# A change to a kernel

A Trainium2 kernel in raw Bass. Each change is traced through the code before it is run; then its result is given, and at the end why.

## The inputs

From the reference program:

~~~python
kernel_name = 'mk_seq_postln_d1_jaxref_r4_80ed1f'
_drawn_inputs = setup_inputs
def setup_inputs(seed: int=0):
    np.random.seed(seed)
    _w = jnp.asarray
    def _L0_attn_setup():
        import jax, jax.numpy as jnp
        import numpy as np
        N_HEADS = 16
        WINDOW = 128
        EPS = 1e-06
        NEG_INF = -1e+30
        def _l2norm(t):
            n = jnp.sqrt(jnp.sum(t * t, axis=-1, keepdims=True))
            return t / jnp.maximum(n, EPS)
        key = jax.random.key(seed)
        ks = jax.random.split(key, 5)
        B, T, D = (2, 512, 256)
        scale = 1.0 / np.sqrt(D)
        return {'x': jax.random.normal(ks[0], (B, T, D), dtype=jnp.float32), 'Wq': jax.random.normal(ks[1], (D, D), dtype=jnp.float32) * scale, 'Wk': jax.random.normal(ks[2], (D, D), dtype=jnp.float32) * scale, 'Wv': jax.random.normal(ks[3], (D, D), dtype=jnp.float32) * scale, 'Wo': jax.random.normal(ks[4], (D, D), dtype=jnp.float32) * scale}
    _L0_attn_in = _L0_attn_setup()
    def _L0_ffn_setup():
        import jax, jax.numpy as jnp
        import numpy as np
        def _binarize(w):
            alpha = jax.lax.stop_gradient(jnp.mean(jnp.abs(w), axis=1, keepdims=True))
            bw = alpha * jnp.sign(w)
            return w + jax.lax.stop_gradient(bw - w)
        key = jax.random.key(seed)
        k1, k2, k3, k4, k5 = jax.random.split(key, 5)
        D, H = (256, 1024)
        x = jax.random.normal(k1, (64, 196, D), dtype=jnp.float32)
        w1 = jax.random.normal(k2, (H, D), dtype=jnp.float32) * 0.02
        b1 = jax.random.normal(k3, (H,), dtype=jnp.float32) * 0.02
        w2 = jax.random.normal(k4, (D, H), dtype=jnp.float32) * 0.02
        b2 = jax.random.normal(k5, (D,), dtype=jnp.float32) * 0.02
        return {'x': x, 'w1': w1, 'b1': b1, 'w2': w2, 'b2': b2}
    _L0_ffn_in = _L0_ffn_setup()
    _d = {'L0_attn_x': _L0_attn_in['x'], 'L0_attn_Wq': _L0_attn_in['Wq'], 'L0_attn_Wk': _L0_attn_in['Wk'], 'L0_attn_Wv': _L0_attn_in['Wv'], 'L0_attn_Wo': _L0_attn_in['Wo'], 'L0_ffn_w1': _L0_ffn_in['w1'], 'L0_ffn_b1': _L0_ffn_in['b1'], 'L0_ffn_w2': _L0_ffn_in['w2'], 'L0_ffn_b2': _L0_ffn_in['b2']}
    _x0 = _d['L0_attn_x']
    _d['L0_attn_x'] = jax.random.normal(jax.random.fold_in(jax.random.key(seed), 1), (1, 4096, 256), dtype=_x0.dtype)
    del _x0
    return _d
def setup_inputs(seed=0):
    import zlib
    import numpy as np
    out = dict(_drawn_inputs(seed))
    spreads = {}
    factors = {'L0_ffn_b1': 8.0, 'L0_ffn_b2': 2.923}
    for name, (base, spread) in spreads.items():
        noise = np.random.default_rng([zlib.crc32(name.encode()), seed]).standard_normal(out[name].shape)
        drawn = base * np.exp(spread * noise) if base else spread * noise
        out[name] = jnp.asarray(drawn.astype(out[name].dtype))
    for name, factor in factors.items():
        out[name] = (out[name] * factor).astype(out[name].dtype)
    return out
~~~

## The kernel

This version passes the check below. Parts that the changes do not touch are left out, as marked.

~~~python
import math
from contextlib import ExitStack
import numpy as np
import concourse.bass as bass
from concourse import mybir
F32 = mybir.dt.float32
F16 = mybir.dt.float16
I32 = mybir.dt.int32
ALU = mybir.AluOpType
ACT = mybir.ActivationFunctionType
AX = mybir.AxisListType
P = 128
D = 256
DC = D // P
T = 4096
NB = T // P
H = 16
HD = D // H
XS = 4
CH = 4
NC = H // CH
HID = 1024
HC = HID // P
GB = 4
NG = NB // GB
LATE = 7
Y_SCALE = 2.0 ** 11
# ... lines 28 to 36 left out
OWN_AT, NEAR_AT = (2, 3, 4, 5), (0, 1)
# ... lines 38 to 56 left out
    before = HIDDEN_BANKS + HIDDEN_BANKS[:at]
# ... lines 58 to 62 left out
def norm_base(i, next3):
    return (i + 3) * NORM_OPS if next3 else NB * NORM_OPS + (i - NB + 3) * (NORM_OPS - 1) - 1
def norm_columns(next3, ln):
    return slice(0 if next3 else 2 * H, 2 * H + 1 if ln else 2 * H)
def build(nc, x, xT, wqkvT, woT, w1, w1T, b1c, w2T, b2, out):
    with ExitStack() as ctx:
        def sb(name, shape, dt=F32):
            return ctx.enter_context(nc.sbuf_tensor(name, shape, dt))
# ... lines 71 to 81 left out
        bias1 = sb("bias1", [P, HC])
        bias2 = sb("bias2", [P, D])
        alpha1 = sb("alpha1", [P, HC])
        alpha2 = sb("alpha2", [P, D])
# ... lines 86 to 103 left out
        qkn = sb("qkn", [P, 2, 2 * D])
        parts = sb("parts", [P, 2, 2 * H, 4, HD], F16)
        qkT = sb("qkT", [P, 2 * (H // 2), XS, P], F16)
# ... lines 107 to 113 stand in the diff
        mv = sb("mv", [P, 2])
        yparts = sb("yparts", [P, 2, 2, DC, GB, P], F16)
        yT = sb("yT", [P, 2, 2, DC, GB, P], F16)
        mv_late = sb("mv_late", [P, LATE, 2])
        late_rstd, zvar, power = sb("late_rstd", [P, LATE]), sb("zvar", [P, LATE]), sb("power", [P, LATE])
        pad = sb("pad", [P, GB])
        resid4 = resid[:].rearrange("p n (k t) -> p n k t", k=DC)
# ... lines 121 to 127 stand in the diff
        h_unscale = sb("h_unscale", [P, 1])
        z = sb("z", [P, GB, D])
        resid_group = resid[:].rearrange("p (g b) d -> p g b d", b=GB)
# ... lines 131 to 134 left out
        shift = sb("shift", [P, 2 * GB])
        fifth_shift = sb("fifth_shift", [P, 2])
        eps = sb("eps", [P, 1])
# ... lines 138 to 143 stand in the diff
        def root_parts(i, next3):
# ... lines 145 to 151 stand in the diff
        first_resid = [sem("first_resid_pair"), sem("second_resid_pair")]
        w2_in, w1t_in, bias_in = sem("w2_in"), sem("w1t_in"), sem("bias_in")
        w1_in = sem("w1_in")
# ... lines 155 to 158 left out
        qkproj_done, sq_done, ss_done, newton, qkn_done = (
            sem(n) for n in ("qkproj_done", "sq_done", "ss_done", "newton", "qkn_done"))
# ... lines 161 to 163 left out
        v_done, v_ready = sem("v_done"), sem("v_ready")
        s_done, exp_done, cut_ready = sem("s_done"), sem("exp_done"), sem("cut_ready")
        pv_done, sums_turned = sem("pv_done"), sem("sums_turned")
        rden_done, onorm_done = sem("rden_done"), sem("onorm_done")
# ... lines 168 to 170 left out
        prep, w2_summed = sem("prep"), sem("w2_summed")
        sgn_ready, bias_ready, means_done = sem("sgn_ready"), sem("bias_ready"), sem("means_done")
        own_cut = sem("own_cut")
        abs_done = sem("abs_done")
        bound_done, bound_turned, bound_max_done, bound_all = (
            sem(n) for n in ("bound_done", "bound_turned", "bound_max_done", "bound_all"))
# ... lines 177 to 189 left out
        def _(sp):
# ... lines 191 to 234 left out
            for dst, src in ((bias1, b1c), (bias2, b2)):
                sp.dma_start(dst[:], src).then_inc(bias_in, 16)
# ... lines 237 to 282 left out
        def _(pe):
            def scores(i, c, par, slot, both):
# ... lines 285 to 292 left out
                count(pe, exp_done, taken)
                windows = ((0, P + P // 2), (P // 2, 2 * P)) if both else ((P, P + P // 2), (P, 2 * P))
                for t in range(2):
                    for hp in range(2):
                        row = slice(64 * hp, 64 * hp + 64)
                        queries = qkT[row, 2 * c + t]
                        for half, (first, last) in enumerate(windows):
# ... lines 300 to 304 left out
                                moving = queries.rearrange("p s q -> p (s q)")[:, at + first:at + last]
                            mm = nc.tensor.matmul(ps[keys, SC + 2 * (c % 2) + hp, 2 * P * t + first:2 * P * t + last],
# ... lines 307 to 316 stand in the diff
                        pe.wait_ge(cut_ready, (q + 1) * (NC // 2) + c // 2 + 1)
                    else:
                        pe.wait_ge(own_cut, c // 2 + 1)
                for n in range(2 if near else 1):
                    for m in range(CH):
                        if n == 0:
                            v, p = faded[:, 0, slot, CH * c + m, :], prob[:, OWN_AT[slot], CH * c + m, :]
                        else:
                            v, p = faded[:, 1, (slot + 1) % XS, CH * c + m, :], prob[:, NEAR_AT[(slot + 1) % 2], CH * c + m, :]
                        mm = nc.tensor.matmul(ps[32 * m:32 * m + HD + 1, OT, P * c:P * c + P], v, p,
                                              start=(n == 0), stop=(n == 1 or not near))
                if c == NC - 1:
                    mm.then_inc(pv_done, 1)
            def project_qk(n, slot):
                pe.wait_ge(x_in[slot], (n - slot) * (32 // XS) + 16)
                count(pe, qkn_done, n - 1)
                for k in range(DC):
                    mm = nc.tensor.matmul(ps[:, QK[slot % 2], :], xt[:, slot, k, :], wqkv[:, k, 0:2 * D],
                                          start=(k == 0), stop=(k == DC - 1))
                mm.then_inc(qkproj_done, 1)
            def project_v(n, slot):
                count(pe, v_ready, n)
                if not isinstance(n, int) or 2 <= n < NB - 1:
                    pe.wait_ge(newton, norm_base(n - 2, True) + NORM_OPS)
                count(pe, onorm_done, n - 3)
                for k in range(DC):
                    mm = nc.tensor.matmul(ps[:, VO, 0:D], xt[:, slot, k, :], wqkv[:, k, 2 * D:3 * D],
                                          start=(k == 0), stop=(k == DC - 1))
                mm.then_inc(v_done, 1)
            def project_out(q, par):
                pe.wait_ge(ot_ready, q + 1)
                pe.wait_ge(sums_turned, q + 2)
                for k in range(DC):
                    mm = nc.tensor.matmul(ps[:, OT, D * par:D * par + D], oT[:, par, k, :], wo[:, k, :],
                                          start=(k == 0), stop=(k == DC - 1))
                mm.then_inc(wo_done, 1)
            def project_late(q):
                pe.wait_ge(ot_ready, q + 1)
                pe.wait_ge(v_ready, NB)
                count(pe, resid_done, q if q > NB - 4 else 0)
                for k in range(DC):
                    mm = nc.tensor.matmul(ps[:, VO, D:2 * D], oT[:, q % 2, k, :], wo[:, k, :],
                                          start=(k == 0), stop=(k == DC - 1))
                mm.then_inc(wo_done, 1)
            def step(i, slot, out=True, pv=True, next1=True, next3=True, both=True, early=False,
                     amid=None, before_values=None, behind=None):
# ... lines 363 to 389 left out
            for k in range(DC):
                pe.wait_ge(wqk_in[k], 16)
                pe.wait_ge(x_in[0], 16)
                mm = nc.tensor.matmul(ps[:, QK[0], :], xt[:, 0, k, :], wqkv[:, k, 0:2 * D], start=(k == 0), stop=(k == DC - 1))
# ... lines 394 to 396 left out
            project_v(0, 0)
# ... lines 398 to 400 left out
            keep_warm(WARM_AGAIN, SC)
            step(0, 0, out=False, pv=False, both=False, early=True)
            step(1, 1, out=False, pv=False, behind=lambda: keep_warm(WARM_BETWEEN, OT))
# ... lines 404 to 406 left out
            with pe.Fori(0, (NB - 12) // XS) as t:
                for n in range(XS):
# ... lines 409 to 415 stand in the diff
                nc.tensor.matmul(bound_at, mean_ones[0:1, :], bound_max[:], start=True, stop=True).then_inc(bound_all, 1)
# ... lines 417 to 428 stand in the diff
                    used = FIRST_BANKS + HIDDEN_BANKS[HC:HC + k]
                    if bank in used:
                        pe.wait_ge(hlo_done, max(at for at, b in enumerate(used) if b == bank) + 1)
                    else:
                        pe.wait_ge(sums_turned, NB)
                else:
                    pe.wait_ge(hlo_done, n * HC + k - bank_age(par * HC + k) + 1)
                if k == 0:
                    pe.wait_ge(y_in[par], (n - par) * 8 + 16)
                for m, (a, c) in enumerate((a, c) for a in range(2) for c in range(DC)):
# ... lines 439 to 450 stand in the diff
                    count(pe, zscaled, g * GB + b - 1)
                if isinstance(g, int) and g == 0:
                    if b == 0:
                        pe.wait_ge(sgn_ready, 2 * GB)
# ... lines 455 to 457 left out
                for m, (a, k) in enumerate((a, k) for a in range(2) for k in range(HC)):
                    if b == 0 and a == 0:
                        pe.wait_ge(hhi_done, high_count(g, k))
                    if b == 0 and a == 1:
                        pe.wait_ge(hlo_done, g * HC + k + 1)
                    mm = nc.tensor.matmul(ps[:, banks[b], 0:D], hid[par][:, a, k, P * b:P * b + P], sgn2[:, k, :],
                                          start=(m == 0), stop=(m == 2 * HC - 1))
                mm.then_inc(ffn2_done, 1)
            def group_step(g, par):
                for b in range(GB):
                    hidden(g + 1, 2 * b, 1 - par)
                    hidden(g + 1, 2 * b + 1, 1 - par)
# ... lines 470 to 496 stand in the diff
            group_step(1, 1)
            with pe.Fori(0, (NG - 4) // 2) as t:
# ... lines 499 to 504 left out
            for n in range(2):
                for m, (a, k) in enumerate((a, k) for a in range(2) for k in range(HC)):
                    mm = nc.tensor.matmul(ps[:, LAST_HALVES[n], 0:P], hid[1][:, a, k, P * (GB - 1):P * GB],
                                          sgn2[:, k, P * n:P * n + P], start=(m == 0), stop=(m == 2 * HC - 1))
                mm.then_inc(ffn2_done, 1)
        @block.scalar
        def _(act):
            def squares(n, par):
                act.wait_ge(qkproj_done, n + 1)
                count(act, ss_done, n)
                nc.scalar.activation(sq[:], ps[:, QK[par], :], ACT.Square, scale=1.0 / QK_SCALE).then_inc(sq_done, 1)
# ... lines 516 to 537 left out
            def step(i, slot, next2=True, next3=True, ln=True, both=True, norm=True, high_first=False,
                     squares_first=False, doubled=True, before_rows=None, amid=None, tail=None):
                par = slot % 2
                own, near = OWN_AT[slot], NEAR_AT[par]
                at = slice(near, own + 1, own - near)
                def exps(c):
                    act.wait_ge(s_done, i * NC + c + 1)
# ... lines 545 to 547 left out
                    if both:
                        to = prob[:, at, CH * c:CH * c + CH, :].rearrange("p s h q -> p h s q")
                        scored = banks.rearrange("p b (t s q) -> p (b t) s q", t=2, s=2)
                    else:
                        to = prob[:, own, CH * c:CH * c + CH, :]
                        scored = banks.rearrange("p b (t q) -> p (b t) q", t=2)[:, :, P:2 * P]
                    nc.scalar.activation(to, scored, ACT.Exp, scale=QK_SCALE ** -2).then_inc(exp_done, 1)
# ... lines 555 to 576 left out
            def norm_of(i, next3, ln):
# ... lines 578 to 580 left out
                root(root_parts(i, next3)[0][:, cols], lnx[:, cols], rnorm[:, cols], newton, base, 1)
            def signs2(quarter):
                rows = slice(quarter * HC // GB, quarter * HC // GB + HC // GB)
                act.wait_ge(w2_in, 16)
                nc.scalar.activation(sgn2[:, rows, :], w2_t[:, rows, :], ACT.Sign).then_inc(sgn_ready, 1)
            def signs1(quarter):
                cols = slice(quarter * HID // GB, quarter * HID // GB + HID // GB)
                act.wait_ge(w1t_in, 16 * XS)
                nc.scalar.activation(sgn1[:, :, cols], w1_t[:, :, cols], ACT.Sign).then_inc(sgn_ready, 1)
# ... lines 590 to 594 left out
            squares(1, 1)
            high_halves(0, 0, first=True)
            norm_of(-2, True, False)
# ... lines 598 to 603 stand in the diff
            step(3, 3, ln=False, squares_first=True)
            with act.Fori(0, (NB - 12) // XS) as t:
                for n in range(XS):
                    step(t * XS + 4 + n, n)
            def high_y(n, b, par):
                act.wait_ge(y_done, n * GB + b + 1)
                count(act, y_in[par], (n - par) * 8)
                nc.scalar.activation(yparts[:, par, 0, :, b, :], resid4[:, n * GB + b, :, :], ACT.Copy).then_inc(yhi_done, 1)
            def gelu_of(n, k, par):
                act.wait_ge(h_done, n * HC + k + 1)
                bank = ps[:, hidden_bank(n, k, par), :]
                nc.scalar.activation(bank, bank, ACT.Gelu, bias=bias1[:, k:k + 1],
                                     scale=alpha1[:, k:k + 1]).then_inc(gelu_done, 1)
            def high_hidden(n, k, par):
                act.wait_ge(gelu_done, n * HC + k + 1)
                nc.scalar.activation(hid[par][:, 0, k, :], ps[:, hidden_bank(n, k, par), :], ACT.Copy,
                                     scale=h_scale[:]).then_inc(hhi_done, 1)
            def activate(n, par, nxt=True):
                if not isinstance(n, int) or n > 1:
                    act.wait_ge(ffn2_done, n * GB - GB)
                for b in range(GB):
                    pair = (2 * b, 2 * b + 1)
                    if nxt and b == 0:
                        high_y(n + 1, 0, 1 - par)
                        high_y(n + 1, 1, 1 - par)
                    for k in pair:
                        gelu_of(n, k, par)
                    for k in pair:
                        high_hidden(n, k, par)
                    if nxt and b == 0:
                        high_y(n + 1, 2, 1 - par)
                        high_y(n + 1, 3, 1 - par)
# ... lines 636 to 663 stand in the diff
            with act.Fori(0, (NG - 4) // 2) as t:
                for par in range(2):
                    activate(t * 2 + 2 + par, par)
            activate(NG - 2, 0)
            activate(NG - 1, 1, nxt=False)
            def end_rows(n, rows, shifts, scales):
                act.wait_ge(end_root, n + 1)
                for b, m in enumerate(rows):
# ... lines 672 to 678 left out
        def _(dve):
            def rsqrt_seed(s, half_, eps, op, done, scale=1.0):
                nc.vector.tensor_scalar(half_, s, eps, -0.5 / scale ** 2, op, ALU.mult).then_inc(done, 1)
            def rsqrt_round(half_, a, b, y, done, base):
                dve.wait_ge(done, base + 3)
                nc.vector.tensor_tensor(a, half_, y, ALU.mult).then_inc(done, 1)
                dve.wait_ge(done, base + 4)
                nc.vector.tensor_tensor(b, a, y, ALU.mult).then_inc(done, 1)
                dve.wait_ge(done, base + 5)
                nc.vector.scalar_tensor_tensor(out=y, in0=b, scalar=1.5, in1=y, op0=ALU.add,
                                               op1=ALU.mult).then_inc(done, 1)
            def turn_sums(q):
                dve.wait_ge(pv_done, q + 1)
# ... lines 692 to 698 stand in the diff
                count(dve, ot_ready, q)
                nc.vector.tensor_tensor(otok[:].rearrange("p b a d -> p a b d"),
                                        turned[:, :, 0:HD].rearrange("p (a b) d -> p a b d", a=2),
                                        to.rearrange("p (a b) -> p a b", a=2).unsqueeze(3).to_broadcast(
                                            [P, 2, H // 2, HD]),
                                        ALU.mult).then_inc(onorm_done, 1)
                dve.wait_ge(onorm_done, q + 1)
                count(dve, wo_done, q - 1)
                nc.vector.transpose(oT[:, par].rearrange("p k t -> p (k t)"),
                                    otok[:].rearrange("p b a d -> p (b a d)")).then_inc(ot_ready, 1)
            def outputs(q):
                turn_sums(q)
                scale_sums(q, q % 2)
            def add_output(q, par=0, late=False):
                if isinstance(q, int) and q == 0:
                    dve.wait_ge(first_resid[0], 16 * 2)
                dve.wait_ge(wo_done, q + 1)
                added = ps[:, VO, D:2 * D] if late else ps[:, OT, D * par:D * par + D]
                nc.vector.tensor_tensor(resid[:, q, :], resid[:, q, :], added, ALU.add).then_inc(resid_done, 1)
            def row_stats(n, to):
                dve.wait_ge(consts, 2)
                dve.wait_ge(resid_done, n + 1)
                count(dve, aggr_done, n)
                nc.vector.bn_stats(stats[:], resid[:, n, :]).then_inc(stats_done, 1)
                dve.wait_ge(consts, 2)
                dve.wait_ge(stats_done, n + 1)
                count(dve, y_done, n if to is mv else 0)
                nc.vector.bn_aggr(to[:], stats[:]).then_inc(aggr_done, 1)
# ... lines 727 to 737 left out
            def fade_values(n, slot):
                dve.wait_ge(v_done, n + 1)
                count(dve, pv_done, n - 3)
                v = ps[:, VO, 0:D].rearrange("p (h d) -> p h d", d=HD)
                nc.vector.tensor_tensor(faded[:, :, slot, :, 0:HD], v.unsqueeze(1).to_broadcast([P, 2, H, HD]),
                                        fade[:].unsqueeze(3).to_broadcast([P, 2, H, HD]), ALU.mult).then_inc(v_ready, 1)
            def sums_of(n):
# ... lines 745 to 747 left out
                nc.vector.tensor_reduce(ss[:], sq[:].rearrange("p (h d) -> p h d", d=HD), AX.X, ALU.add).then_inc(ss_done, 1)
            def seeds_of(n, ln):
                to = root_parts(n - 3, True)[0]
# ... lines 751 to 758 left out
            def round_of(i, next3, ln):
                cols = norm_columns(next3, ln)
                rsqrt_round(*(part[:, cols] for part in root_parts(i, next3)), rnorm[:, cols], newton, norm_base(i, next3))
            def normalise_rows(n, par):
                dve.wait_ge(newton, norm_base(n - 3, True) + NORM_OPS)
                count(dve, lo_done, n - 1)
                nc.vector.tensor_tensor(qkn[:, par, :].rearrange("p (h d) -> p h d", d=HD),
                                        ps[:, QK[par], :].rearrange("p (h d) -> p h d", d=HD),
                                        rnorm[:, 0:2 * H].unsqueeze(2).to_broadcast([P, 2 * H, HD]),
                                        ALU.mult).then_inc(qkn_done, 1)
            def y_row(n, next3):
                dve.wait_ge(consts, 2)
                dve.wait_ge(newton, norm_base(n + 4, next3) + NORM_OPS)
                nc.vector.tensor_scalar(resid[:, n, :], resid[:, n, :], mv[:, 0:1],
                                        rnorm[:, 2 * H:2 * H + 1], ALU.subtract, ALU.mult).then_inc(y_done, 1)
# ... lines 774 to 801 left out
            nc.vector.memset(ps[:, OT, :], 0.0).then_inc(consts, 1)
# ... lines 803 to 811 left out
            for n in range(2):
                nc.vector.tensor_scalar(fade_parts[:, n, :, :], slope_of[:], positions[:, n:n + 1], None,
                                        ALU.mult).then_inc(layout, 1)
            dve.wait_ge(fade_made, 1)
            nc.vector.tensor_tensor(fade[:], fade_parts[:, :, 0, :], fade_parts[:, :, 1, :], ALU.mult).then_inc(fade_made, 1)
# ... lines 817 to 820 left out
            def abs_w2(first, last):
                cols = slice(first, last)
                dve.wait_ge(w2_in, 16)
                nc.vector.tensor_reduce(w2_sum[:, cols], w2_t[:, :, cols].rearrange("p k d -> p d k"), AX.X, ALU.add,
                                        apply_absolute_value=True).then_inc(w2_summed, 1)
            def abs_w1(first, last):
                rows = slice(first, last)
                dve.wait_ge(w1_in, 16 * XS)
                nc.vector.tensor_reduce(alpha1[:, rows], w1_nat[:, rows, :], AX.X, ALU.add,
                                        apply_absolute_value=True).then_inc(abs_done, 1)
            def take_bound():
                dve.wait_ge(bound_turned, 1)
                nc.vector.tensor_reduce(bound_max[:], turned_at, AX.X, ALU.max).then_inc(bound_max_done, 1)
# ... lines 834 to 858 left out
            fade_values(2, 2)
            seeds_of(4, False)
            round_of(1, True, False)
            normalise_rows(4, 0)
            abs_w2(P, P + P // 2)
            sums_of(5)
            fade_values(3, 3)
            seeds_of(5, False)
            turn_sums(0)
            round_of(2, True, False)
            normalise_rows(5, 1)
            scale_sums(0, 0)
            sums_of(6)
            fade_values(4, 0)
            seeds_of(6, False)
            step(4, 0, prev_ln=False)
            dve.wait_ge(first_resid[1], 16 * 2)
# ... lines 876 to 926 stand in the diff
                nc.vector.scalar_tensor_tensor(out=hid[par][:, 1, k, :], in0=bank, scalar=h_scale[:],
                                               in1=hid[par][:, 0, k, :], op0=ALU.mult,
                                               op1=ALU.subtract).then_inc(hlo_done, 1)
            def scale_out(g, b, banks=ZBANKS):
                m = g * GB + b
                dve.wait_ge(ffn2_done, m + 1)
                if not isinstance(g, int) or g > 0:
                    dve.wait_ge(zsum, m - GB + 1)
                nc.vector.tensor_tensor(z[:, b, :], ps[:, banks[b], 0:D], alpha2[:], ALU.mult).then_inc(zscaled, 1)
            def statistics(g, b, par, stat=None):
# ... lines 937 to 939 left out
                if b == 0:
                    count(dve, z_ready, g * GB - GB - (2 if isinstance(g, int) and g == NG - 1 else 0))
# ... lines 942 to 947 left out
            def normalise(g, b, par):
# ... lines 949 to 952 left out
                nc.vector.tensor_scalar(resid[:, m, :], resid[:, m, :], zmv[:, par, b, 0:1], zrstd[:, par, b:b + 1],
                                        ALU.subtract, ALU.mult).then_inc(z_ready, 1)
            def late_row(b):
                dve.wait_ge(consts, 2)
                dve.wait_ge(late_rooted, 1)
                nc.vector.tensor_scalar(resid[:, NB - LATE + b, :], resid[:, NB - LATE + b, :], mv_late[:, b, 0:1],
                                        late_rstd[:, b:b + 1], ALU.subtract, ALU.mult).then_inc(y_done, 1)
# ... lines 960 to 968 left out
            def finish_group(g, par):
                for b in range(GB):
# ... lines 971 to 978 left out
                    elif b == 1:
                        if isinstance(g, int) and g == NG - 2:
                            dve.wait_ge(zrooted, NG - 2)
                            nc.vector.scalar_tensor_tensor(out=fifth_shift[:], in0=zmv[:, 1, 2:4, 0], scalar=-1.0,
                                                           in1=zrstd[:, 1, 2:4], op0=ALU.mult,
                                                           op1=ALU.mult).then_inc(end_root, 1)
# ... lines 985 to 991 left out
            def end_shift(n, mean, cols):
                dve.wait_ge(end_rooted, n + 1)
                nc.vector.scalar_tensor_tensor(out=shift[:, cols], in0=mean, scalar=-1.0, in1=rnorm[:, cols], op0=ALU.mult,
                                               op1=ALU.mult).then_inc(end_root, 1)
            def last_half(n):
# ... lines 997 to 999 left out
                nc.vector.tensor_tensor(z[:, GB - 1, cols], ps[:, LAST_HALVES[n], 0:P], alpha2[:, cols],
                                        ALU.mult).then_inc(zscaled, 1)
                dve.wait_ge(zscaled, NB + n)
                dve.wait_ge(yb_done, NB)
                nc.vector.tensor_tensor(resid[:, NB - 1, cols], z[:, GB - 1, cols], resid[:, NB - 1, cols],
                                        ALU.add).then_inc(zlast_sum, 1)
# ... lines 1006 to 1008 left out
            def finish_last():
# ... lines 1010 to 1026 left out
                nc.vector.bn_aggr(zmv[:, 1, GB - 1, :], last_stats[:]).then_inc(zaggr, 1)
                dve.wait_ge(end_rooted, 3)
                for b in (2, 3):
# ... lines 1030 to 1061 stand in the diff
            for g in range(1, NG - 2):
                finish_group(g, g % 2)
            finish_group(NG - 2, 0)
            finish_last()
        @block.gpsimd
        def _(pool):
            nc.gpsimd.iota(idx_i[:], pattern=[[0, 1]], base=0, channel_multiplier=1).then_inc(idx_made, 1)
            nc.gpsimd.memset(power[:], -0.5)
            nc.gpsimd.memset(pad[:], LN_EPS * Y_SCALE ** 2)
# ... lines 1071 to 1076 left out
            def cut_tile(i, pair, slot, near):
                chunks = pool.to_reg(i * NC + 2 * pair + 2)
                pool.wait_ge(id_zero, 2)
                pool.wait_ge(exp_done, chunks)
# ... lines 1081 to 1084 left out
            def cut_pair(i, pair, slot, both=True):
                own = cut_tile(i, pair, slot, 0)
                if both:
                    cut_tile(i, pair, slot, 1).then_inc(cut_ready, 1)
# ... lines 1089 to 1100 left out
            def step(i, slot, next2=True, both=True, low_at=1, behind=None):
                for pair in range(NC // 2):
                    if next2 and pair == low_at:
                        low_halves(i + 2, slot % 2)
                    cut_pair(i, pair, slot, both)
                if behind:
                    behind()
# ... lines 1108 to 1118 left out
            def low_y(n, b, par):
                m = n * GB + b
                blocks = m + 1
                pool.wait_ge(id_zero, 2)
                pool.wait_ge(yhi_done, blocks)
                nc.gpsimd.tensor_tensor(yparts[:, par, 1, :, b, :], resid4[:, m, :, :], yparts[:, par, 0, :, b, :],
                                        ALU.subtract).then_inc(ylo_done, 1)
            def add_b2(n, b):
# ... lines 1127 to 1130 left out
                nc.gpsimd.tensor_tensor(resid[:, m, :], resid[:, m, :], bias2[:], ALU.add).then_inc(yb_done, 1)
            def add_residual(g, b):
# ... lines 1133 to 1137 left out
                nc.gpsimd.tensor_tensor(resid[:, m, :], z[:, b, :], resid[:, m, :], ALU.add).then_inc(zsum, 1)
            def root(g, par):
# ... lines 1140 to 1142 left out
                nc.gpsimd.tensor_tensor(zvar[:, 0:GB], zmv[:, par, :, 1], pad[:, 0:GB], ALU.add).then_inc(padded, 1)
# ... lines 1144 to 1146 left out
            def late_root():
                pool.wait_ge(aggr_done, NB)
                nc.gpsimd.tensor_scalar(zvar[:], mv_late[:, :, 1], LN_EPS, Y_SCALE ** -2, ALU.add, ALU.mult).then_inc(padded, 1)
                pool.wait_ge(padded, 1)
                nc.gpsimd.tensor_tensor(late_rstd[:], zvar[:], power[:], ALU.pow).then_inc(late_rooted, 1)
            def end_root_of(n, summed, var, cols):
                blocks = cols.stop - cols.start
                pool.wait_ge(zaggr, summed)
                nc.gpsimd.tensor_tensor(zvar[:, 0:blocks], var, pad[:, 0:blocks], ALU.add).then_inc(padded, 1)
                pool.wait_ge(padded, NG + n)
                nc.gpsimd.tensor_tensor(rnorm[:, cols], zvar[:, 0:blocks], power[:, 0:blocks], ALU.pow).then_inc(end_rooted, 1)
            def group_step(g, par, nxt2=True):
                if nxt2:
                    for b in range(GB):
                        low_y(g + 2, b, par)
                for b in range(GB):
                    add_residual(g, b)
                    if b == 0:
                        if isinstance(g, int) and g == 0:
                            late_root()
                        else:
                            root(g - 1, 1 - par)
# ... lines 1169 to 1185 stand in the diff
                    add_b2(n, b)
            group_step(0, 0)
# ... lines 1188 to 1224 left out
~~~

## The check

Each version is built for the chip and then run in the instruction-level simulator with its race detector on. The run must end, and the outputs must be finite and agree with the reference within bounds. A version can fail by a data race, a semaphore race, a deadlock, NaN or inf, wrong values, a read of memory that it has not written, or a refusal by the build. The simulator fills memory that was never written with NaN and refuses most reads of bytes that still belong to an earlier tile.

## Change 1, to the kernel above

~~~diff
--- before.py
+++ after.py
@@ -107,7 +107,6 @@
         faded = sb("faded", [P, 2, XS, H, HD + 1])
         prob = sb("prob", [P, XS + 2, H, P])
         turned = sb("turned", [P, H, 2 * HD])
-        rden = sb("rden", [P, H])
         otok = sb("otok", [P, H // 2, 2, HD])
         oT = sb("oT", [P, 2, DC, P])
         stats = sb("stats", [P, 6])
@@ -121,7 +120,7 @@
         hid = [at.rearrange("p s n -> p (s n)").bitcast(F16).rearrange("p (a k n) -> p a k n", a=2, k=HC)
                for at in (w12[:], prob[:, NEAR_AT[0]:NEAR_AT[1] + 1].rearrange("p s h q -> p s (h q)"))]
         bound = sb("bound", [P, HC])
-        hpos = sb("hpos", [P, HC])
+        abs_bias = sb("abs_bias", [P, HC])
         bound1 = sb("bound1", [P, 1])
         bound_max = sb("bound_max", [1, 1])
         h_scale = sb("h_scale", [P, 1])
@@ -138,6 +137,7 @@
         ps = ctx.enter_context(nc.psum_tensor("ps", [P, 8, 512], F32))
         QK, VO, SC, OT = (0, 2), 1, 3, 7
         rden_in_psum = ps[:, VO, D + 192:D + 192 + H]
+        late_rden = ps[:, VO, 0:H]
         parts_in_psum = tuple(ps[:, VO, D + 64 * n:D + 64 * n + 2 * H + 1] for n in range(3))
         def in_psum(i, next3):
             return next3 and (not isinstance(i, int) or i >= 0)
@@ -145,7 +145,7 @@
             return parts_in_psum if in_psum(i, next3) else (half[:], nt_a[:], nt_b[:])
         ZBANKS, LAST_ZBANKS = (0, 1, 0, 1), (0, 1, 2, 3)
         LAST_HALVES = 3, 4
-        turned_at, bound_at, mean_at = ps[0:1, SC + 3, 0:P], ps[:, SC + 3, P:P + 1], ps[:, VO, 0:D]
+        turned_at, bound_at, mean_at = ps[0:1, VO, D:D + P], ps[:, VO, D + P:D + P + 1], ps[:, VO, 0:D]
         x_in = [sem(f"x_in_{n}") for n in range(XS)]
         wqk_in = [sem(f"wqk_in_{k}") for k in range(DC)]
         wv_in, wo_in = sem("wv_in"), sem("wo_in")
@@ -307,10 +307,11 @@
                                                   qkT[row, H // 2 + 2 * c + t, slot, keys], moving,
                                                   start=True, stop=True)
                 mm.then_inc(s_done, 1)
-            def weighted_sum(q, c, slot, near=True):
+            def weighted_sum(q, c, slot, near=True, added_at=0):
                 if c == 0:
                     pe.wait_ge(v_ready, q + 2 if near else NB)
                     count(pe, sums_turned, q)
+                if c == added_at:
                     count(pe, resid_done, q - 1 if not isinstance(q, int) or q < NB - 2 else 0)
                 if c % 2 == 0:
                     if near:
@@ -409,7 +410,8 @@
                     step(t * XS + 4 + n, n)
             def turn_bound():
                 pe.wait_ge(bound_done, 1)
-                pe.wait_ge(exp_done, NB * NC)
+                pe.wait_ge(v_ready, NB)
+                pe.wait_ge(onorm_done, NB - 3)
                 nc.tensor.transpose(turned_at, bound1[:], id32[:]).then_inc(bound_turned, 1)
             def spread_bound():
                 pe.wait_ge(bound_max_done, 1)
@@ -417,12 +419,11 @@
             def hidden(n, k, par):
                 bank = hidden_bank(n, k, par)
                 if isinstance(n, int) and n == 0:
+                    pe.wait_ge(sgn_ready, 3 + k // 2)
                     if k < 2:
                         pe.wait_ge(qkn_done, NB - 1 + k)
                     elif k < 6:
                         pe.wait_ge(exp_done, NB * NC - (k < 4))
-                        if bank == SC + 3:
-                            pe.wait_ge(abs_done, 7)
                     else:
                         pe.wait_ge(hlo_done, FIRST_BANKS.index(bank) + 1)
                 elif isinstance(n, int) and n == 1:
@@ -439,12 +440,9 @@
                     mm = nc.tensor.matmul(ps[:, bank, :], sgn1[:, c, P * k:P * k + P], yT[:, par, a, c, :, :],
                                           start=(m == 0), stop=(m == 2 * DC - 1))
                 mm.then_inc(h_done, 1)
-            def first_hidden():
-                pe.wait_ge(sgn_ready, 4)
-                hidden(0, 0, 0)
             def means():
                 pe.wait_ge(w2_summed, 3)
-                pe.wait_ge(v_ready, NB)
+                pe.wait_ge(abs_done, 6)
                 nc.tensor.matmul(mean_at, mean_ones[:], w2_sum[:], start=True, stop=True).then_inc(means_done, 1)
             def second(g, b, par, banks=ZBANKS):
                 if b < 2 or banks is ZBANKS:
@@ -470,27 +468,50 @@
                     second(g, b, par)
             for n in range(5):
                 step(NB - 8 + n, n % XS)
-            step(NB - 3, 1, next3=False, amid=first_hidden)
-            step(NB - 2, 2, next3=False, amid=lambda: hidden(0, 1, 0))
-            step(NB - 1, 3, next1=False, next3=False, before_values=means)
+            def score_pair(i, pair, slot):
+                for c in (2 * pair, 2 * pair + 1):
+                    scores(i, c, slot % 2, slot, True)
+            score_pair(NB - 3, 0, 1)
+            for c in (0, 1):
+                weighted_sum(NB - 5, c, 3, added_at=2)
+            project_out(NB - 7, 1)
+            project_v(NB - 2, 2)
+            score_pair(NB - 3, 1, 1)
+            for c in (2, 3):
+                weighted_sum(NB - 5, c, 3, added_at=2)
+            score_pair(NB - 2, 0, 2)
+            hidden(0, 0, 0)
+            project_out(NB - 6, 0)
+            project_v(NB - 1, 3)
+            score_pair(NB - 2, 1, 2)
+            for c in range(NC):
+                weighted_sum(NB - 4, c, 0)
+            score_pair(NB - 1, 0, 3)
+            hidden(0, 1, 0)
+            project_out(NB - 5, 1)
+            turn_bound()
+            score_pair(NB - 1, 1, 3)
+            spread_bound()
+            means()
+            for c in range(NC):
+                weighted_sum(NB - 3, c, 1)
             pe.wait_ge(prep, 1)
             project_late(NB - 4)
-            turn_bound()
             hidden(0, 2, 0)
-            spread_bound()
             hidden(0, 3, 0)
             for c in range(NC):
                 weighted_sum(NB - 2, c, 2)
+            project_late(NB - 3)
             hidden(0, 4, 0)
-            project_late(NB - 3)
             for c in range(NC):
                 weighted_sum(NB - 1, c, 3, near=False)
             hidden(0, 5, 0)
             project_late(NB - 2)
             hidden(0, 6, 0)
             hidden(0, 7, 0)
+            hidden(1, 0, 1)
             project_late(NB - 1)
-            for b, chunks in enumerate(((0, 1, 2), (3, 4), (5, 6), (7,))):
+            for b, chunks in enumerate(((1, 2), (3, 4), (5, 6), (7,))):
                 for k in chunks:
                     hidden(1, k, 1)
                 second(0, b, 0)
@@ -598,6 +619,8 @@
             squares(2, 0)
             high_halves(1, 1, first=True)
             norm_of(-1, True, False)
+            signs2(0)
+            signs2(1)
             step(0, 0, ln=False, both=False, high_first=True, doubled=False)
             step(1, 1, ln=False, squares_first=True)
             step(2, 2, ln=False, squares_first=True)
@@ -636,28 +659,28 @@
             def high_pair():
                 high_y(1, 2, 1)
                 high_y(1, 3, 1)
+            def middle_signs():
+                signs1(2)
+                signs1(3)
             def last_signs():
                 signs2(2)
                 signs2(3)
-            step(NB - 8, 0, amid=lambda: signs1(0), tail=lambda: high_y(0, 0, 0))
-            step(NB - 7, 1, amid=lambda: signs1(1), tail=lambda: high_y(0, 1, 0))
-            step(NB - 6, 2, amid=lambda: signs1(2), tail=lambda: high_y(0, 2, 0))
-            step(NB - 5, 3, amid=lambda: signs1(3), tail=lambda: high_y(0, 3, 0))
-            step(NB - 4, 0, amid=lambda: signs2(0), tail=lambda: high_y(1, 0, 1))
-            step(NB - 3, 1, next3=False, ln=False, before_rows=lambda: signs2(1), tail=lambda: high_y(1, 1, 1))
-            step(NB - 2, 2, next2=False, next3=False, ln=False, before_rows=last_signs)
-            step(NB - 1, 3, next2=False, next3=False, ln=False)
+            step(NB - 8, 0, tail=lambda: high_y(0, 0, 0))
+            step(NB - 7, 1, tail=lambda: high_y(0, 1, 0))
+            step(NB - 6, 2, tail=lambda: high_y(0, 2, 0))
+            step(NB - 5, 3, tail=lambda: high_y(0, 3, 0))
+            step(NB - 4, 0, amid=lambda: signs1(0))
+            step(NB - 3, 1, next3=False, ln=False, amid=lambda: signs1(1), tail=lambda: high_y(1, 0, 1))
+            step(NB - 2, 2, next2=False, next3=False, ln=False, amid=middle_signs, tail=lambda: high_y(1, 1, 1))
+            step(NB - 1, 3, next2=False, next3=False, ln=False, amid=last_signs, tail=high_pair)
             nc.scalar.preload_act_table_set("gelu_and_others")
-            act.wait_ge(abs_done, 6)
+            act.wait_ge(abs_done, 5)
             gelu_of(0, 0, 0)
             gelu_of(0, 1, 0)
-            act.wait_ge(abs_done, 9)
+            act.wait_ge(abs_done, 8)
             high_hidden(0, 0, 0)
             high_hidden(0, 1, 0)
-            gelu_of(0, 2, 0)
-            high_hidden(0, 2, 0)
-            high_pair()
-            for k in range(3, HC):
+            for k in range(2, HC):
                 gelu_of(0, k, 0)
                 high_hidden(0, k, 0)
             activate(1, 1)
@@ -692,7 +715,7 @@
                 count(dve, onorm_done, q)
                 nc.vector.transpose(turned[:].rearrange("p b d -> p (b d)"), ps[:, OT, :]).then_inc(sums_turned, 1)
             def scale_sums(q, par):
-                to = rden[:] if isinstance(q, int) and q >= NB - 4 else rden_in_psum
+                to = late_rden if isinstance(q, int) and q >= NB - 3 else rden_in_psum
                 dve.wait_ge(sums_turned, q + 1)
                 nc.vector.reciprocal(to, turned[:, :, HD]).then_inc(rden_done, 1)
                 dve.wait_ge(rden_done, q + 1)
@@ -876,51 +899,63 @@
             with dve.Fori(0, (NB - 12) // XS) as t:
                 for n in range(XS):
                     step(t * XS + 5 + n, (n + 1) % XS)
+            def size_of_bias():
+                dve.wait_ge(bias_in, 16 * 2)
+                nc.vector.scalar_tensor_tensor(out=abs_bias[:], in0=bias1[:], scalar=-1.0, in1=bias1[:], op0=ALU.mult,
+                                               op1=ALU.max).then_inc(abs_done, 1)
             def bound_rows():
-                dve.wait_ge(abs_done, 2)
-                nc.vector.scalar_tensor_tensor(out=bound[:], in0=bias1[:], scalar=-1.0, in1=alpha1[:], op0=ALU.mult,
-                                               op1=ALU.add).then_inc(abs_done, 1)
-                nc.vector.tensor_tensor(hpos[:], bias1[:], alpha1[:], ALU.add).then_inc(abs_done, 1)
+                dve.wait_ge(abs_done, 3)
+                nc.vector.tensor_tensor(bound[:], abs_bias[:], alpha1[:], ALU.add).then_inc(abs_done, 1)
                 dve.wait_ge(abs_done, 4)
-                nc.vector.tensor_tensor(bound[:], bound[:], hpos[:], ALU.max).then_inc(abs_done, 1)
+                nc.vector.tensor_reduce(bound1[:], bound[:], AX.X, ALU.max).then_inc(bound_done, 1)
                 nc.vector.tensor_scalar(alpha1[:], alpha1[:], 1.0 / (D * Y_SCALE), None, ALU.mult).then_inc(abs_done, 1)
-                dve.wait_ge(abs_done, 6)
-                nc.vector.tensor_reduce(bound1[:], bound[:], AX.X, ALU.max).then_inc(bound_done, 1)
             def scale_bound():
                 dve.wait_ge(bound_all, 1)
                 nc.vector.tensor_scalar(bound1[:], bound_at, 1e-30 / HID, HID * 2.0 ** -14, ALU.max, ALU.mult).then_inc(abs_done, 1)
             def hidden_scales():
+                dve.wait_ge(abs_done, 6)
+                nc.vector.reciprocal(h_scale[:], bound1[:]).then_inc(abs_done, 1)
                 dve.wait_ge(abs_done, 7)
-                nc.vector.reciprocal(h_scale[:], bound1[:]).then_inc(abs_done, 1)
-                dve.wait_ge(abs_done, 8)
                 nc.vector.tensor_scalar(h_scale[:].bitcast(I32), h_scale[:].bitcast(I32), 0x7F800000, None,
                                         ALU.bitwise_and).then_inc(abs_done, 1)
-                dve.wait_ge(abs_done, 9)
+                dve.wait_ge(abs_done, 8)
                 nc.vector.tensor_scalar(h_unscale[:].bitcast(I32), h_scale[:].bitcast(I32), -1.0, float(254 << 23),
                                         ALU.mult, ALU.add).then_inc(abs_done, 1)
-            def keep_means():
+            def second_scale():
                 dve.wait_ge(means_done, 1)
-                nc.vector.tensor_copy(alpha2[:], mean_at).then_inc(prep, 1)
-            def second_scale():
-                dve.wait_ge(prep, 1)
-                dve.wait_ge(abs_done, 10)
-                nc.vector.tensor_scalar(alpha2[:], alpha2[:], h_unscale[:], Y_SCALE, ALU.mult, ALU.mult).then_inc(abs_done, 1)
-            def last_quarter():
-                abs_w2(P + P // 2, D)
-            def first_rows():
-                abs_w1(0, HC // 2)
-                dve.wait_ge(bias_in, 16 * 2)
-                nc.vector.tensor_scalar(bias2[:], bias2[:], Y_SCALE, None, ALU.mult).then_inc(bias_ready, 1)
-            def means_and_rows():
-                keep_means()
-                abs_w1(HC // 2, HC)
-                bound_rows()
+                dve.wait_ge(abs_done, 9)
+                nc.vector.tensor_scalar(alpha2[:], mean_at, h_unscale[:], Y_SCALE, ALU.mult, ALU.mult).then_inc(prep, 1)
+            def late_stats(n):
+                row_stats(n, mv_late[:, n - NB + LATE, :])
             for n in range(3):
                 step(NB - 7 + n, n + 1)
             step(NB - 4, 0)
-            step(NB - 3, 1, next3=False, late=last_quarter)
-            step(NB - 2, 2, prev_ln=False, prev3=False, next3=False, late=first_rows)
-            step(NB - 1, 3, prev_ln=False, prev3=False, next1=False, next3=False, aside=means_and_rows)
+            turn_sums(NB - 6)
+            scale_sums(NB - 6, 0)
+            round_of(NB - 4, True, True)
+            normalise_rows(NB - 1, 1)
+            add_output(NB - 7, 1)
+            fade_values(NB - 2, 2)
+            y_row(NB - 8, True)
+            late_stats(NB - 7)
+            size_of_bias()
+            abs_w1(0, HC // 2)
+            turn_sums(NB - 5)
+            scale_sums(NB - 5, 1)
+            add_output(NB - 6, 0)
+            fade_values(NB - 1, 3)
+            abs_w1(HC // 2, HC)
+            bound_rows()
+            late_stats(NB - 6)
+            turn_sums(NB - 4)
+            scale_sums(NB - 4, 0)
+            abs_w2(P + P // 2, D)
+            take_bound()
+            add_output(NB - 5, 1)
+            late_stats(NB - 5)
+            scale_bound()
+            hidden_scales()
+            second_scale()
             def hidden_low(n, k, par):
                 bank = ps[:, hidden_bank(n, k, par), :]
                 dve.wait_ge(hhi_done, high_count(n, k))
@@ -1030,32 +1065,26 @@
                     m = NB - GB + b
                     nc.vector.tensor_scalar(resid[:, m, :], resid[:, m, :], zmv[:, 1, b, 0:1], rnorm[:, GB + b:GB + b + 1],
                                             ALU.subtract, ALU.mult).then_inc(last_row, 1)
-            def late_stats(n):
-                row_stats(n, mv_late[:, n - NB + LATE, :])
             turn_sums(NB - 3)
             add_output(NB - 4, late=True)
-            take_bound()
             scale_sums(NB - 3, 1)
-            scale_bound()
-            hidden_scales()
-            second_scale()
+            hidden_low(0, 0, 0)
             late_stats(NB - 4)
             turn_sums(NB - 2)
-            hidden_low(0, 0, 0)
+            hidden_low(0, 1, 0)
+            add_output(NB - 3, late=True)
             scale_sums(NB - 2, 0)
-            add_output(NB - 3, late=True)
-            hidden_low(0, 1, 0)
             hidden_low(0, 2, 0)
             turn_sums(NB - 1)
             hidden_low(0, 3, 0)
+            add_output(NB - 2, late=True)
             scale_sums(NB - 1, 1)
-            add_output(NB - 2, late=True)
             hidden_low(0, 4, 0)
             hidden_low(0, 5, 0)
+            add_output(NB - 1, late=True)
+            hidden_low(0, 6, 0)
+            hidden_low(0, 7, 0)
             late_stats(NB - 3)
-            hidden_low(0, 6, 0)
-            add_output(NB - 1, late=True)
-            hidden_low(0, 7, 0)
             late_stats(NB - 2)
             late_stats(NB - 1)
             finish_first()
@@ -1169,17 +1198,19 @@
                     if nxt2:
                         add_b2(g + 2, b)
             low_y(0, 0, 0)
-            step(NB - 7, 1, behind=lambda: low_y(0, 1, 0))
-            step(NB - 6, 2, behind=lambda: low_y(0, 2, 0))
-            step(NB - 5, 3, behind=lambda: low_y(0, 3, 0))
-            step(NB - 4, 0)
-            step(NB - 3, 1)
+            step(NB - 7, 1, low_at=0, behind=lambda: low_y(0, 1, 0))
+            step(NB - 6, 2, low_at=0, behind=lambda: low_y(0, 2, 0))
+            step(NB - 5, 3, low_at=0, behind=lambda: low_y(0, 3, 0))
+            step(NB - 4, 0, low_at=0)
+            step(NB - 3, 1, low_at=0)
             step(NB - 2, 2, next2=False)
             for pair in range(NC // 2):
                 cut_tile(NB - 1, pair, 3, 1).then_inc(cut_ready, 1)
                 cut_tile(NB - 1, pair, 3, 0).then_inc(own_cut, 1)
             for b in range(GB):
                 low_y(1, b, 1)
+            pool.wait_ge(bias_in, 16 * 2)
+            nc.gpsimd.tensor_scalar(bias2[:], bias2[:], Y_SCALE, 1.0, ALU.mult, ALU.mult).then_inc(bias_ready, 1)
             pool.wait_ge(bias_ready, 1)
             for n in range(2):
                 for b in range(GB):
~~~

### Trace

1. Hunks in order.
- `rden` and `hpos` go, `abs_bias` [P, HC] comes. `late_rden` is VO columns 0:16.
- `turned_at` and `bound_at` move from bank 6 to VO, columns 256:384 and 384.
- `weighted_sum` gets `added_at`. `turn_bound` and `means` get new waits. `hidden(0, k)` waits on `sgn_ready` 3 + k//2.
- The last three PE steps are written out; `hidden(1, 0, 1)` moves ahead of `project_late(NB - 1)`.
- ACT: the signs are reordered, `high_pair` moves, and the `abs_done` waits become 5 and 8.
- DVE: the bound chain is renumbered, the last steps are written out, and the tail is reordered.
- Pool: `low_at=0`, and the scaling of `bias2` moves here.

2. Count `abs_done`. `size_of_bias` gives 1, the two `abs_w1` give 2 and 3, the add into `bound` 4, the scaling of `alpha1` 5, `scale_bound` 6, the reciprocal 7, the mask 8, `h_unscale` 9. The add waits for 3. The row maximum and the in-place write of `alpha1` follow the wait for 4, so the add has read `alpha1`. ACT waits for 5 before `gelu_of`, which covers scaled `alpha1` and, through `size_of_bias`, `bias_in` 32. It waits for 8 before `h_scale` is used. All counts match.

3. Values of the bound. max(a-b, a+b) equals a+|b|, and `abs_bias` is max(-b, b). `bound1` is overwritten by `scale_bound` only after `bound_all`, which follows the transpose that read it. `alpha2` now comes straight from `mean_at` times `h_unscale` times `Y_SCALE`, the same product. It has one PSUM tensor input, and the pointer scalar is in SBUF.

4. Count `sgn_ready`. `signs2(0)` and `signs2(1)` give 1 and 2 before step 0; `signs1(0..3)` give 3 to 6; `signs2(2)` and `signs2(3)` give 7 and 8. hidden(0,0) and (0,1) read columns 0:256, quarter 0, and wait for 3. k=2 waits for 4, k=5 for 5, k=7 for 6. `second(0,0)` waits for 8. Each count names the right quarter. Could the early `w2_in` wait block ACT? DVE already reads `w2_t` before the loop, but the issuing SP lines and the place of `sgn2` are left out.

5. OT in the rewritten steps. `weighted_sum(NB-5, 0 and 1)` writes columns 0:256 without a `resid_done` wait. The last reader there is `add_output(NB-8)`, par 0. `sums_turned` at NB-5 means `turn_sums(NB-6)` completed; the DVE queue is strict FIFO, and the written-out order implies that `add_output(NB-8)` belongs to the step before. `project_out(NB-7, 1)` then writes columns 256:512, leaving c=0,1 intact. c=2 waits for `resid_done` NB-6, which is `add_output(NB-7)`. Only then are 256:512 overwritten, and `turn_sums(NB-5)` sees four complete blocks. The accumulation groups are closed before the other group's start flag, so cleared bits harm nothing.

6. The next OT trips. `project_out(NB-6,0)` waits for `sums_turned` NB-4; `weighted_sum(NB-4)` waits for `resid_done` NB-5. `project_out(NB-5,1)` waits for `sums_turned` NB-3; `weighted_sum(NB-3)` waits for `resid_done` NB-4. The pattern holds.

7. VO, where bank collisions matter. `project_v(NB-2)` waits for the last in-PSUM norm, NB-4, and for `onorm_done` NB-5. `project_v(NB-1)` waits for `onorm_done` NB-4 and `v_ready` NB-1. `scale_sums(NB-4)` now writes VO too, but needs `pv_done` NB-3, issued behind `project_v(NB-1)`. `turn_bound` waits for `v_ready` NB and `onorm_done` NB-3, thus for that use of `rden_in_psum`. Does `turned_at` overwrite live `parts_in_psum`? `round_of(NB-4)` precedes `fade_values(NB-1)`, whose increment is `v_ready` NB. That closes it.

8. The bound chain alternates PE and DVE on VO: `bound_turned`, `bound_max_done`, `bound_all`, `abs_done` 6, `means_done`, `prep`. Each write or read waits for the one before. `project_late(NB-4)` comes after `prep`.

9. `late_rden`. DVE runs `add_output(NB-4)` after `wo_done` NB-3, then writes VO 0:16. The next PE write of VO, `project_late(NB-3)`, needs `ot_ready` NB-2, after the use. The reordered tail puts `add_output(NB-3)` before `scale_sums(NB-2)` and `add_output(NB-2)` before `scale_sums(NB-1)`, so the same alternation holds. Placing the scale first would have left PE and DVE on the bank together; the code does not.

10. Deadlock before the tail. DVE reaches `take_bound` after `scale_sums(NB-4)`; PE has issued `weighted_sum(NB-4)` by then, and it issues `project_out(NB-5)` before the transpose that `take_bound` waits for. `add_output(NB-5)` has its `wo_done`. `means` needs `w2_summed` 3, and the last `abs_w2` precedes `take_bound`. `abs_w1` needs `w1_in` earlier than before; the SP lines that load it are left out.

11. Deadlock in the tail. `hidden_low(0,0)` needs ACT's `high_hidden`, hence all exps and hidden(0,0) and (0,1), all issued. `turn_sums(NB-1)` needs `weighted_sum(NB-1)`, which needs `sums_turned` NB-1, earlier on DVE. `add_output(NB-2)` needs `project_late(NB-2)`, behind hidden(0,5) only. hidden(0,6) and (0,7) need the `hlo_done` of an earlier use of their bank; DVE gives 1 to 6 before it blocks at `add_output(NB-1)`.

12. hidden(1,0) now stands before `project_late(NB-1)`. If its bank were that of hidden(0,6) or (0,7), it would want `hlo_done` 7 or 8, which DVE gives only after `add_output(NB-1)`: a cycle. If its bank is OT or one of the others, the wait is `sums_turned` NB or at most 6, which is met. The bank tuples are left out, so this stays open. `y_in[1]` needs `high_pair`, now ahead of the gelus, and Pool's `low_y(1, b)` after the cuts; neither waits on this part.

13. Statistics. `late_stats` runs NB-7 to NB-1 in order, indices 0 to 6, each after its `add_output`. `y_row(NB-8)` uses `mv` before any late row, and the late rows write `mv_late`.

14. Overlays. `hid[0]` lies on `w12`: ACT's signs come before the gelus, whose `gelu_done` `high_hidden` waits for, and DVE's last `abs_w2` precedes `abs_done` 8. `hid[1]` lies on near probabilities: `gelu_of(1,0)` needs an `h_done` that PE gives after `weighted_sum(NB-2)`, and PE completes matmuls in order.

15. Pool. `low_halves(i+2)` before the cuts of i needs `qkn_done` of i+2; DVE gets there after `turn_sums(i-3)`, which needs the cuts of i-2, already made. No cycle is seen. `bias2` waits for `bias_in` 32 and is SBUF only; `add_b2` follows the `bias_ready` wait.

16. Weighing. No printed line yields a fault. The riskiest new access is the transpose into `turned_at` in bank VO, closed by `pe.wait_ge(onorm_done, NB - 3)` together with `v_ready` NB. What remains is a possible deadlock through the unseen bank of hidden(1,0) or unseen SP waits. The forecast is a pass.

Verdict before the run: it passes the check (chance of passing: 79 in 100).

### Result

The version failed with a data race.

~~~text
PsumBankConflict: PSUM bank conflict (core 0): DVE WRITE(ps) and the earlier Activation READ(ps) both use PSUM bank 1, partitions 0-31, and nothing orders them: the earlier instruction is Activation instruction #308 and engine DVE is only synchronized with Activation instructions through #304.
Prior Instruction I-3282 : ACT Activation wait:S[newton]>=187 out=[dt.float32@lnx_set:[[33, 128], [1, 33]]] in=[dt.float32@ps_set+768:[[4096, 128], [1, 33]], 0, -2, 0] func=ActivationFunctionType.Ln  update:S[newton]++1
Current Instruction I-4420 : DVE Reciprocal wait:S[sums_turned]>=27 out=[dt.float32@ps_set+960:[[4096, 128], [1, 16]]] in=[dt.float32@turned_set+16:[[512, 128], [32, 16]]]  update:S[rden_done]++1
~~~

## Trying a fix

The current instruction, DVE's `Reciprocal` waiting for `sums_turned` 27, is `scale_sums(NB - 6, 0)`: it writes `rden_in_psum`, 960 = 512 + D + 192, in bank 1. The prior one, ACT's `Ln` waiting for `newton` 187, reads `parts_in_psum[0]` at 768, the same bank. With NORM_OPS likely 6, 187 is `norm_base(NB - 4, True)` + 1. The written-out DVE steps put the reciprocal before `round_of(NB - 4, True, True)`; `sums_turned` and `pv_done` say nothing of that `Ln`. The printed start turns, rounds, normalises and only then scales. The repair can put a wait past the `Ln` before the bank write; the wait for base + 3 in `rsqrt_round` is one, so swapping the two calls suffices. The later rewritten scales all follow this round, and their steps have `next3=False`, so they need no swap.

~~~diff
--- before.py
+++ after.py
@@ -932,6 +932,6 @@
             step(NB - 4, 0)
             turn_sums(NB - 6)
+            round_of(NB - 4, True, True)
             scale_sums(NB - 6, 0)
-            round_of(NB - 4, True, True)
             normalise_rows(NB - 1, 1)
             add_output(NB - 7, 1)
~~~

The round waits for `newton` past both ACT operations of row NB-4, so the reciprocal then follows the `Ln`. No count changes. `project_v(NB - 2)` already waits for this round through `newton`, and ACT's part of it needs only scores issued earlier, so no cycle should arise. The bank of `hidden(1, 0, 1)`, the left-out SP waits and the reordered tail could still hide a second fault; they weigh more than the swap. Chance of passing: 74 in 100.

The patched version passed the check.

The run confirms that the swap leaves no conflict or deadlock the check reports; no chip was used. It cures the fault and gives up only starting the reciprocal before the round. Placing `scale_sums(NB - 6, 0)` after `normalise_rows(NB - 1, 1)`, as the printed start does, is another place. "needs only scores issued earlier" is false: the `Ln` also waits for `newton`, DVE's seed; the rest of ACT's step is a guess at left-out lines. "Both ACT operations of row NB-4" is wrong too: NB-4 is the index of the norm, and `normalise_rows(NB - 1, 1)` and `y_row(NB - 8, True)` wait for it, so it serves rows NB-1 and NB-8.

## Why change 1 failed

The Trainium skill's PSUM page makes bank and quadrant decide, so disjoint columns do not separate ScalarE and VectorE. Before the change the body of DVE's `step` ordered these calls; it is left out, so the protection seen in the printed start likely held there too.

A chip would be exposed whenever the two accesses overlap in time: the overlap raises `PSUM_COLLISION` and can corrupt the read (not run).

The trace in hindsight. Step 7 went wrong. It named bank collisions, yet checked `rden_in_psum` mainly against PE and `parts_in_psum` only against PE's writes. It never set the moved DVE write against ACT's reads of the same bank. It placed `round_of(NB-4)` before `fade_values(NB-1)`, but not against `scale_sums(NB - 6, 0)`.

The printed lines were enough to raise the question, though the call of `norm_of` inside ACT's `step` is left out: `rden_in_psum` and `parts_in_psum` both name VO, `norm_of` roots `root_parts(i, next3)[0]` on ACT, and the wait for base + 3 stands in `rsqrt_round`.

Step 16 is therefore false in "No printed line yields a fault", and it ranked the PE transpose as the riskiest access instead. Step 5 misnames the last reader of OT columns 0:256: `weighted_sum(NB-6)` had likely already waited for `add_output(NB-8)` and rewritten them, so the last reader is `turn_sums(NB-6)`. The `sums_turned` wait covers it, so that step's conclusion stands. Step 12 left a possible cycle open; the patched version keeps that order and ended in the simulator, so the check met no deadlock there.

To carry over. When a hand-written schedule moves an access to a shared PSUM bank ahead of a call that waits for another engine, list every other engine's reads and writes of that bank in the same quadrants, disjoint columns included, and find the wait that orders each before or after the moved access.
